# A change to a kernel

A Trainium2 kernel in raw Bass. Each change is traced through the code before it is run; then its result is given, and at the end why.

## The inputs

From the reference program:

~~~python
kernel_name = 'mk_adj_resnorm_d4_adj_r2_8a01af'
~~~

The reference program's inputs, by name, type and shape:

~~~text
x: float32 [128, 64, 256]
adj: int32 [64, 64]
L0_gnn_W_heads: float32 [4, 256, 256]
L0_gnn_a_heads: float32 [4, 512]
L0_gnn_W_out: float32 [1024, 256]
L0_gnn_a_out: float32 [512]
L0_gnn_w1: float32 [256, 256]
L0_gnn_b1: float32 [256]
L0_gnn_w2: float32 [256, 256]
L0_gnn_b2: float32 [256]
L0_gnn_ln_gamma: float32 [256]
L0_gnn_ln_beta: float32 [256]
L1_gnn_Wq: float32 [256, 256]
L1_gnn_bq: float32 [256]
L1_gnn_Wk: float32 [256, 256]
L1_gnn_bk: float32 [256]
L1_gnn_Wv: float32 [256, 256]
L1_gnn_bv: float32 [256]
L1_gnn_Wo: float32 [256, 256]
L1_gnn_bo: float32 [256]
L2_gnn_W: float32 [256, 512]
L2_gnn_b: float32 [256]
L3_gnn_W: float32 [256, 128]
L3_gnn_a: float32 [2, 128, 1]
~~~

## The kernel

This version passes the check below. Parts that the changes do not touch are left out, as marked.

~~~python
from contextlib import ExitStack
import concourse.bass as bass
from concourse import mybir
F32 = mybir.dt.float32
F32R = mybir.dt.float32r
F16 = mybir.dt.float16
I32 = mybir.dt.int32
ALU = mybir.AluOpType
ACT = mybir.ActivationFunctionType
AX_X = mybir.AxisListType.X
P = 128
NODES = 64
D = 256
C = D // P
T = 2
G = T * P
H0 = 4
H1 = 8
HC = 4
DH = D // H1
D3 = 128
BIG = -(2.0 ** 100)
EPS = 1e-5
MAGIC = float(0x5F3759DF)
ORDER = "FL" * 25
def take(first, later):
    at, done = {"F": 0, "L": 0}, {"F": 0, "L": 0}
    stream = {"F": first, "L": later}
    for k in ORDER:
        at[k] += 1
        while done[k] < at[k]:
            done[k] = next(stream[k], 99)
    assert min(done.values()) == 99, done
def alone(parts):
    for _ in parts:
        pass
class Banks:
    def __init__(self, tensor, full, free, uses):
        self.tensor, self.full, self.free, self.uses = tensor, full, free, uses
        self.n = len(full)
    def per_group(self, b):
        return (self.uses - b + self.n - 1) // self.n
    def bank(self, u):
        return self.tensor[:, u % self.n, :]
    def before(self, g, u):
        return g * self.per_group(u % self.n) + u // self.n + 1
    def acquire(self, pe, g, u):
        pe.wait_ge(self.free[u % self.n], self.before(g, u))
    def arrived(self, eng, g, u):
        eng.wait_ge(self.full[u % self.n], self.before(g, u))
    def evacuated(self, eng, g, u):
        eng.wait_ge(self.free[u % self.n], self.before(g, u) + 1)
    def filled(self, ins, u):
        ins.then_inc(self.full[u % self.n], 1)
    def release(self, ins, u):
        ins.then_inc(self.free[u % self.n], 1)
class Chain:
    def __init__(self, eng, sem, per_group):
        self.eng, self.sem, self.per_group = eng, sem, per_group
    def start(self, g):
        self.base, self.n = g * self.per_group, 0
    def add(self, ins):
        self.n += 1
        ins.then_inc(self.sem, 1)
    def link(self, ins):
        self.add(ins)
        self.eng.wait_ge(self.sem, self.base + self.n)
    def end(self):
        assert self.n == self.per_group, (self.n, self.per_group)
def build_program(nc, io):
    groups = io["x"].shape[0] // G
    with ExitStack() as ctx:
        def sb(name, shape, dt):
            return ctx.enter_context(nc.sbuf_tensor(name, shape, dt))
        def sem(name):
            return ctx.enter_context(nc.semaphore(name))
        def pair(name, shape):
            return sb(name + "_hi", shape, F32R), sb(name + "_lo", shape, F32R)
# ... lines 79 to 88 left out
        same = sb("same_graph", [P, P], F32R)
        mask0 = sb("mask0", [P, NODES], F32R)
        mask1 = sb("mask1", [P, NODES], F32)
# ... lines 92 to 108 left out
        at = [0]
        def w32(*shape):
            n = 1
            for s in shape:
                n *= s
            v = work[:, at[0]:at[0] + n]
            at[0] += n
            if len(shape) == 2:
                v = v.rearrange("p (a b) -> p a b", a=shape[0])
            if len(shape) == 3:
                v = v.rearrange("p (a b c) -> p a b c", a=shape[0], b=shape[1])
            return v
# ... lines 121 to 140 left out
        sc = w32(T * H1, NODES)
# ... lines 142 to 172 left out
        def rpair(name, shape):
            return sb(name + "_hi", shape, F32R), sb(name + "_lo", shape, F32R)
# ... lines 175 to 196 left out
        qt = rpair("qt", [P, C, G])
        kt = rpair("kt", [P, C, G])
        kd = rpair("k_diag", [P, C, T, HC, P])
# ... lines 200 to 206 left out
        dg3 = [kt[s][:, 0, 0:T * NODES] for s in range(2)]
        pt3 = [kt[s][:, 1, 0:T * P].rearrange("p (t n) -> p t n", t=T) for s in range(2)]
        pb3 = [pb1[s][:, 0, 0:T, :] for s in range(2)]
        psum_a = ctx.enter_context(nc.psum_tensor("psum_a", [P, 4, 512], F32))
        psum_b = ctx.enter_context(nc.psum_tensor("psum_b", [P, 4, 512], F32))
        A = Banks(psum_a, [sem(f"a_full{i}") for i in range(4)], [sem(f"a_free{i}") for i in range(4)], 19)
        B = Banks(psum_b, [sem(f"b_full{i}") for i in range(4)], [sem(f"b_free{i}") for i in range(4)], 26)
# ... lines 214 to 263 left out
        v_lo = sem("v_lo")
        kd_loaded = sem("kd_loaded")
        s_ready = sem("s_ready")
        s_exp = sem("s_exp")
# ... lines 268 to 285 left out
        out_rows = io["out"].rearrange("(g t p) n -> g p t n", t=T, p=P)
        def bc(v, shape):
            return v.broadcast_to(shape)
        def col(v):
            return v.rearrange("p (n a) -> p n a", a=1)
        def row(name):
            return io[name].rearrange("(a n) -> a n", a=1)
        def own_heads(eng, copy, g, n):
            t, c = n // C, n % C
            u = 9 + 2 * n
            B.arrived(eng, g, u)
            for h in range(HC):
                last = copy(ot1[32 * h:32 * h + 32, c, t * P:t * P + P], B.bank(u)[32 * h:32 * h + 32, h * P:h * P + P])
            B.release(last, u)
        RAW0, RAW1 = 6, 7
        block = ctx.enter_context(nc.Block())
        @block.sync
        def _(sp):
            def first(*pairs):
                for dst, src in pairs:
                    sp.dma_start(dst, src).then_inc(raw_loaded, 16)
            first((raw_wh, io["w_heads"].rearrange("h (c p) n -> p h c n", p=P)),
                  (raw_wo, io["w_out"].rearrange("(k p) n -> p k n", p=P)),
                  (raw_w3, io["w3"].rearrange("(c p) n -> p c n", p=P)),
                  (raw_a, io["a_heads"].rearrange("(a h) (k n) -> a h k n", a=1, k=2).broadcast_to([P, H0, 2, D])),
                  (raw_ao, io["a_out"].rearrange("(a k n) -> a k n", a=1, k=2).broadcast_to([P, 2, D])),
                  (raw_a3, io["a3"].rearrange("(a k) n -> a k n", a=1).broadcast_to([P, 2, D3])))
            sp.wait_ge(set_act, 6)
            sp.wait_ge(set_dve, 6)
            first((raw_wp[:, 0], io["wqT"].rearrange("(c p) n -> p c n", p=P)),
                  (raw_wp[:, 1], io["wkT"].rearrange("(c p) n -> p c n", p=P)),
                  (raw_wp[:, 2], io["wvT"].rearrange("(c p) n -> p c n", p=P)),
                  (raw_wp[:, 3], io["woT"].rearrange("(c p) n -> p c n", p=P)),
                  (raw_wf[:, 0], io["w1"].rearrange("(c p) n -> p c n", p=P)),
                  (raw_wf[:, 1], io["w2"].rearrange("(c p) n -> p c n", p=P)),
                  (raw_wm, io["wmT"].rearrange("(k c p) n -> p k c n", k=2, p=P)))
            sp.wait_ge(set_act, 9)
            sp.wait_ge(set_dve, 9)
            def rows(g, first=False):
                if not first:
                    sp.wait_ge(x_split, 5 * g)
                sp.dma_start(x_in, x_rows[g]).then_inc(x_loaded, 16)
                sp.dma_start(xt_in, x_cols[g]).then_inc(x_loaded, 16)
            def keys(g):
                for s in range(2):
                    if s == 0:
                        sp.wait_ge(k_hi, g + 1)
                    else:
                        B.evacuated(sp, g, 1)
                    for h in range(HC):
                        rows = slice(32 * h, 32 * h + 32)
                        sp.dma_start(kd[s][rows, :, :, h, :].bitcast(F32),
                                     kt[s][rows].rearrange("p c (t n) -> p c t n", t=T).bitcast(F32)).then_inc(kd_loaded, 16)
            def store(g):
                sp.wait_ge(res_ready, g + 1)
                sp.dma_start(out_rows[g], res).then_inc(stored, 16)
            sp.sem_inc(stored, 16)
            rows(0, first=True)
            rows(1)
            keys(0)
            with sp.Fori(0, groups - 2) as g:
                rows(g + 2)
                store(g)
                keys(g + 1)
            store(groups - 2)
            keys(groups - 1)
            store(groups - 1)
            sp.wait_ge(stored, 16 * groups + 16)
        @block.gpsimd
        def _(pool):
            po = nc.gpsimd
            for dst, src in ((b2_bc[:, :], row("b2").broadcast_to([P, D])),
                             (gamma_bc[:, :], row("gamma").broadcast_to([P, D])),
                             (beta_bc[:, :], row("beta").broadcast_to([P, D])),
                             (bo_bc[:, :], row("bo").broadcast_to([P, D])),
                             (degb_bc[:, :], row("bm").broadcast_to([P, D])),
                             (adj_i[0:NODES, :], io["adj"]), (adj_i[NODES:P, :], io["adj"]),
                             (adjt_i[0:NODES, :], io["adjT"]), (adjt_i[NODES:P, :], io["adjT"])):
                pool.dma_start(dst, src).then_inc(const_loaded, 16)
            for n, (dst, src) in enumerate(((b1c, "b1"), (bqc, "bq"), (bkc, "bk"), (bvc, "bv"))):
                pool.dma_start(dst[:, :], io[src]).then_inc(const_loaded, 16)
            po.memset(wide, 0.0).then_inc(pool_set, 1)
            po.memset(eye2[:, :], 0.0).then_inc(pool_set, 1)
            po.memset(same[:, :].bitcast(F32), 0.0).then_inc(pool_set, 1)
            po.memset(adj_t[:, :].bitcast(F32), 0.0).then_inc(pool_set, 1)
            for t in (*pb, *pb1, *kd):
                v = t[tuple([slice(None)] * len(t.shape))]
                po.memset(v.bitcast(F32) if t.dtype == F32R else v, 0.0).then_inc(pool_set, 1)
            pool.wait_ge(pool_set, 10)
            po.affine_select(out=wide, in_=wide, compare_op=ALU.not_equal, fill=1.0, base=0,
                             pattern=[[-1, P]], channel_multiplier=1).then_inc(pool_set, 1)
            po.affine_select(out=eye2[:, :], in_=eye2[:, :], compare_op=ALU.not_equal, fill=1.0, base=0,
                             pattern=[[-1, NODES]], channel_multiplier=1).then_inc(pool_set, 1)
            pool.wait_ge(pool_set, 12)
            po.affine_select(out=eye2[:, :], in_=eye2[:, :], compare_op=ALU.not_equal, fill=1.0, base=-NODES,
                             pattern=[[-1, NODES]], channel_multiplier=1).then_inc(pool_set, 1)
            po.memset(three_halves[:, :], 1.5).then_inc(pool_set, 1)
            po.tensor_copy(ident[:, :], wide).then_inc(pool_set, 1)
            po.tensor_copy(ident16[:, :], wide).then_inc(pool_set, 1)
            pool.wait_ge(pool_set, 16)
            pool.wait_ge(const_loaded, 16 * 13)
            pool.wait_ge(set_dve, 16)
            def newton(nr, variance, n_ready, steps, n0):
                v, q, y = nr[:, 0, :], nr[:, 1, :], nr[:, 3, :]
                pool.wait_ge(variance, n_ready)
                n = 0
                for _ in range(3):
                    for o, a, b, op in ((q, y, y, ALU.mult), (q, q, v, ALU.mult),
                                        (q, q, three_halves[:, 0:1].broadcast_to([P, T]), ALU.add), (y, y, q, ALU.mult)):
                        po.tensor_tensor(o, a, b, op).then_inc(steps, 1)
                        n += 1
                        if n < 12:
                            pool.wait_ge(steps, n0 + n)
            def l0(g, first=False):
                if not first:
                    pool.wait_ge(x1_ready, g)
                pool.wait_ge(x_loaded, 32 * g + 32)
                po.tensor_tensor(x_beta, x_in, bc(beta_bc[:, :].rearrange("p (a n) -> p a n", a=1), [P, T, D]),
                                 ALU.add).then_inc(x_split, 1)
                po.tensor_scalar(xt[0][:, :, :], xt_in, 1.0, None, ALU.mult).then_inc(x_split, 1)
# ... lines 406 to 411 left out
                for s, v in enumerate((fsm_hi, fsm_lo)):
                    po.tensor_tensor(dg[s].rearrange("p (a n) -> p a n", n=NODES),
                                     bc(col(v[:, :, :].bitcast(F32).rearrange("p t h -> p (t h)")), [P, T * H0, NODES]),
                                     bc(eye2[:, :].rearrange("p (a n) -> p a n", a=1), [P, T * H0, NODES]),
                                     ALU.mult).then_inc(diag_ready, 1)
                yield 1
                pool.wait_ge(row_max_ready, g + 1)
                po.tensor_tensor(lg, lg, bc(col(rmax[:, 0, :]), [P, T * H0, NODES]), ALU.subtract).then_inc(logits_ready, 1)
                yield 2
                pool.wait_ge(row_sum_ready, g + 1)
                po.tensor_tensor(pr, lg, bc(col(rden[:, 0, :]), [P, T * H0, NODES]), ALU.mult).then_inc(prob_ready, 1)
                yield 8
                for h in range(H0):
# ... lines 425 to 441 left out
            def l13(g):
                pool.wait_ge(x1_ready, g + 1)
                po.tensor_tensor(x1b, x1, bc(bo_bc[:, :].rearrange("p (a n) -> p a n", a=1), [P, T, D]),
                                 ALU.add).then_inc(x1b_ready, 1)
                yield 4
                pool.wait_ge(s_sum_ready, g + 1)
                po.tensor_tensor(sc, sc, bc(col(sden[:, 0, :]), [P, T * H1, NODES]), ALU.mult).then_inc(s_prob, 1)
                yield 11
                newton(nr1, b_variance, 3 * g + 1, b_newton, 36 * g)
                yield 12
                pool.wait_ge(x16_hi, 2 * g + 1)
                po.tensor_tensor(x16[:, 1], x2, x16[:, 0], ALU.subtract).then_inc(x16_lo, 1)
                po.tensor_tensor(x2b, x2, bc(degb_bc[:, :].rearrange("p (a n) -> p a n", a=1), [P, T, D]),
                                 ALU.add).then_inc(x1b_ready, 1)
                yield 15
# ... lines 457 to 461 left out
                newton(nr1, b_variance, 3 * g + 3, b_newton, 36 * g + 24)
            alone(l0(0, first=True))
            with pool.Fori(1, groups) as g:
                take(l0(g), l13(g - 1))
            alone(l13(groups - 1))
        @block.scalar
        def _(act):
# ... lines 469 to 482 left out
            def softmax_parts(eng, g, logits, ready, exp_done, n=1, scale=1.0):
                eng.wait_ge(ready, n * g + n)
                sc_.activation(logits, logits, ACT.Exp, scale=scale).then_inc(exp_done, 1)
            def high(g, src, dst, ready, done):
                act.wait_ge(ready, g + 1)
                sc_.activation(dst[0:NODES, :, 0:NODES], src[0:NODES], ACT.Copy).then_inc(done, 1)
                sc_.activation(dst[NODES:P, :, NODES:P], src[NODES:P], ACT.Copy).then_inc(done, 1)
# ... lines 490 to 507 left out
                def elu_exp(n, u):
                    A.arrived(act, g, u)
                    if n >= 2:
                        A.evacuated(act, g, 8 + n - 2)
                    sc_.activation(ex[n % 2], A.bank(u).rearrange("p (c n) -> p c n", c=C), ACT.Exp).then_inc(ex_ready, 1)
                def elu_high(n, u, dst):
                    A.evacuated(act, g, u)
                    sc_.activation(dst, hf[n % 2], ACT.Copy).then_inc(ht_hi, 1)
# ... lines 516 to 550 left out
            def cols(g, n, u):
                B.arrived(act, g, u)
                B.release(sc_.activation(xt1[:, :, :, :].rearrange("p s c n -> p (s c n)"),
                                         B.bank(u).bitcast(F16), ACT.Copy), u)
            def l13(g):
# ... lines 556 to 568 left out
                for q, (a, b) in enumerate(((0, NODES), (NODES, P))):
                    sc_.activation(pb1[0][a:b, :, :, a:b].rearrange("p t h n -> p (t h) n"), sc[a:b], ACT.Copy).then_inc(s_ph, 1)
                yield 6
                def turned(n):
                    B.arrived(act, g, 8 + 2 * n)
                    if n >= 2:
                        B.arrived(act, g, 9 + 2 * (n - 2))
                    B.release(sc_.activation(pt1[:, n % 2], B.bank(8 + 2 * n).bitcast(F16).rearrange("p (s n) -> p s n", s=2),
                                             ACT.Copy), 8 + 2 * n)
# ... lines 578 to 620 left out
        def _(dve):
# ... lines 622 to 655 left out
            ve.tensor_scalar(mask0[:, :], adj_f[:, :], 0.0, BIG, ALU.is_le, ALU.mult).then_inc(set_dve, 1)
            ve.tensor_scalar(mask1[:, :], adj_f[:, :], 0.0, BIG, ALU.is_equal, ALU.mult).then_inc(set_dve, 1)
            ve.tensor_copy(adj_t[0:NODES, 0:NODES], adjt_i[0:NODES, :]).then_inc(set_dve, 1)
            ve.tensor_copy(adj_t[NODES:P, NODES:P], adjt_i[NODES:P, :]).then_inc(set_dve, 1)
# ... lines 660 to 685 left out
            def norm_apply(src, dst, mv, nr, steps, n, add):
                dve.wait_ge(steps, n)
                for t in range(T):
                    add[t](ve.tensor_scalar(dst[:, t, :], src[:, t, :], mv[:, 0, t:t + 1], nr[:, 3, t:t + 1],
                                            ALU.subtract, ALU.mult))
            def leaky_max(ch, e, mx, slope, last=None):
                if slope is not None:
                    ch.link(ve.scalar_tensor_tensor(e, e, slope, e, ALU.mult, ALU.max))
                ins = ve.tensor_reduce(mx, e, AX_X, ALU.max)
                if last is None:
                    ch.link(ins)
                else:
                    ins.then_inc(last, 1)
            def soft_logits(ch, e, mx, slope, done):
                leaky_max(ch, e, mx, slope)
                ve.tensor_tensor(e, e, bc(col(mx), list(e.shape)), ALU.subtract).then_inc(done, 1)
            def inverse_sum(ch, e, dn, ok=False, last=None):
                ch.link(ve.tensor_reduce(dn, e, AX_X, ALU.add))
                if ok:
                    ch.link(ve.tensor_scalar(dn, dn, row_ok[:, 0:1], None, ALU.mult))
                ins = ve.reciprocal(dn, dn)
                if last is None:
                    ch.link(ins)
                else:
                    ins.then_inc(last, 1)
            def soft_probs(ch, e, pr_, dn, done):
                inverse_sum(ch, e, dn)
                ve.tensor_tensor(pr_, e, bc(col(dn), list(e.shape)), ALU.mult).then_inc(done, 1)
            def low(pr_, hi, lo, done):
                for a, b in ((0, NODES), (NODES, P)):
                    ve.tensor_tensor(lo[a:b, :, a:b], pr_[a:b], hi[a:b, :, a:b], ALU.subtract).then_inc(done, 1)
            def l0(g):
                ch = ca
                ca.start(g)
                A.arrived(dve, g, 0)
                A.release(ve.tensor_copy(f_raw, A.bank(0)[:, 0:16 * T].rearrange("p (t n) -> p t n", t=T)), 0)
                A.evacuated(dve, g, 0)
                ch.link(ve.tensor_tensor(f_sum, f_raw[:, :, 0:8], f_raw[:, :, 8:16], ALU.add))
                ch.link(ve.tensor_copy(fsm_hi[:, :, :], f_sum[:, :, H0:2 * H0]))
                ve.tensor_tensor(fsm_lo[:, :, :], f_sum[:, :, H0:2 * H0], fsm_hi[:, :, :].bitcast(F32),
                                 ALU.subtract).then_inc(scores_ready, 1)
                yield 1
                A.arrived(dve, g, 1)
                for t in range(T):
                    last = ve.tensor_tensor(lg[:, t * H0:(t + 1) * H0, :],
                                            A.bank(1)[:, t * H0 * NODES:(t + 1) * H0 * NODES].rearrange("p (h n) -> p h n", h=H0),
                                            bc(col(f_sum[:, t, 0:H0]), [P, H0, NODES]), ALU.add)
                    if t < T - 1:
                        ch.add(last)
                A.release(last, 1)
                A.evacuated(dve, g, 1)
                leaky_max(ch, lg, rmax[:, 0, :], 0.01, row_max_ready)
                yield 2
# ... lines 739 to 745 left out
                for t in range(T):
                    for c in range(C):
                        u = 4 + C * t + c
                        dve.wait_ge(zt_hi, 4 * g + C * t + c + 1)
                        A.release(ve.tensor_tensor(zt[1][:, c, :, t * P:t * P + P],
                                                   A.bank(u).rearrange("p (h n) -> p h n", h=H0),
                                                   zt[0][:, c, :, t * P:t * P + P].bitcast(F32), ALU.subtract), u)
                    yield 6 + t
                def elu(n, u):
                    dve.wait_ge(ex_ready, 5 * g + n + 1)
                    ch.link(ve.tensor_scalar(ex[n % 2], ex[n % 2], 1.0, -1.0, ALU.min, ALU.add))
                    if n >= 2:
                        dve.wait_ge(ht_lo, 5 * g + n - 1)
                    A.release(ve.scalar_tensor_tensor(hf[n % 2], A.bank(u).rearrange("p (c n) -> p c n", c=C), 0.0,
                                                      ex[n % 2], ALU.max, ALU.add), u)
                for h in range(H0):
                    elu(h, 8 + h)
                    yield 8 + h
                for t in range(T):
                    dve.wait_ge(wh2_hi, T * g + t + 1)
                    ch.add(ve.tensor_copy(g2[:, t, :], A.bank(12 + t)[:, D:D + 2]))
                    A.release(ve.tensor_tensor(wh2[1][:, t, :], A.bank(12 + t)[:, 0:D + 2],
                                               wh2[0][:, t, :].bitcast(F32), ALU.subtract), 12 + t)
                    yield 12 + t
                A.evacuated(dve, g, 13)
                ch.link(ve.tensor_copy(fsm_hi[:, 0, 0:T], g2[:, :, 1]))
                ch.link(ve.tensor_tensor(fsm_lo[:, 0, 0:T], g2[:, :, 1], fsm_hi[:, 0, 0:T].bitcast(F32), ALU.subtract))
                for s, v in enumerate((fsm_hi, fsm_lo)):
                    ve.tensor_tensor(dg2[s].rearrange("p (a n) -> p a n", n=NODES),
                                     bc(col(v[:, 0, 0:T].bitcast(F32)), [P, T, NODES]),
                                     bc(eye2[:, :].rearrange("p (a n) -> p a n", a=1), [P, T, NODES]),
                                     ALU.mult).then_inc(diag2_ready, 1)
                e2 = lg[:, 0:T, :]
                A.arrived(dve, g, 14)
                A.release(ve.tensor_tensor(e2, A.bank(14)[:, 0:T * NODES].rearrange("p (t n) -> p t n", t=T),
                                           bc(g2[:, :, 0:1], [P, T, NODES]), ALU.add), 14)
                A.evacuated(dve, g, 14)
                soft_logits(ch, e2, rmax[:, 0, 0:T], 0.01, logits2_ready)
                yield 14
                dve.wait_ge(exp2_ready, g + 1)
                soft_probs(ch, e2, pr[:, 0:T, :], rden[:, 0, 0:T], prob2_ready)
                yield 15
                dve.wait_ge(prob2_ready, g + 1)
                dve.wait_ge(ph2_ready, 2 * g + 2)
                low(pr[:, 0:T, :], pb2[0], pb2[1], pl2_ready)
                yield 18
                elu(4, 16)
                yield 20
                A.arrived(dve, g, 18)
                A.release(ve.tensor_tensor(y0, A.bank(18).rearrange("p (t n) -> p t n", t=T),
                                           bc(b2_bc[:, :].rearrange("p (a n) -> p a n", a=1), [P, T, D]), ALU.add), 18)
                A.evacuated(dve, g, 18)
                norm_stats(ch, y0, st0, mv0, nr0, a_variance)
                yield 22
                norm_apply(y0, z0, mv0, nr0, a_newton, 24 * g + 12, [ch.add, ch.link])
                ch.link(ve.tensor_tensor(z0, z0, bc(gamma_bc[:, :].rearrange("p (a n) -> p a n", a=1), [P, T, D]), ALU.mult))
                ch.link(ve.tensor_tensor(z0, z0, x_beta, ALU.add))
                norm_stats(ch, z0, st0, mv0, nr0, a_variance)
                yield 24
                norm_apply(z0, x1, mv0, nr0, a_newton, 24 * g + 24, [ch.add, lambda i: i.then_inc(x1_ready, 1)])
                ca.end()
            def l13(g):
                ch = cb
                cb.start(g)
                for u, dst, bias, hi in ((1, kt, bkc, k_hi), (2, qt, bqc, q_hi)):
                    dve.wait_ge(hi, g + 1)
                    for c in range(C):
                        last = ve.scalar_tensor_tensor(dst[1][:, c, :], B.bank(u)[:, c * G:(c + 1) * G], bias[:, c:c + 1],
                                                       dst[0][:, c, :].bitcast(F32), ALU.add, ALU.subtract)
                    B.release(last, u)
                dve.wait_ge(v_hi, g + 1)
                B.release(ve.tensor_tensor(vv[1][:, :, :], B.bank(3).rearrange("p (t n) -> p t n", t=T),
                                           vv[0][:, :, :].bitcast(F32), ALU.subtract), 3)
                yield 1
                for t in range(T):
                    for c in range(C):
                        u = 4 + C * t + c
                        B.arrived(dve, g, u)
                        s4 = B.bank(u).rearrange("p (h n) -> p h n", h=HC)
                        for a, b in ((0, NODES), (NODES, P)):
                            k0 = t * H1 + c * HC
                            last = ve.tensor_tensor(sc[a:b, k0:k0 + HC, :], s4[a:b, :, a:b],
                                                    bc(mask1[a:b, :].rearrange("p (a n) -> p a n", a=1), [NODES, HC, NODES]),
                                                    ALU.add)
                            if a == 0:
                                ch.add(last)
                        B.release(last, u)
                    yield 2 + t
                for u in range(4, 8):
                    B.evacuated(dve, g, u)
                soft_logits(ch, sc, smax[:, 0, :], None, s_ready)
                yield 4
                dve.wait_ge(s_exp, g + 1)
                inverse_sum(ch, sc, sden[:, 0, :], ok=True, last=s_sum_ready)
                yield 5
                dve.wait_ge(s_prob, g + 1)
                dve.wait_ge(s_ph, 2 * g + 2)
                for a, b in ((0, NODES), (NODES, P)):
                    ve.tensor_tensor(pb1[1][a:b, :, :, a:b].rearrange("p t h n -> p (t h) n"), sc[a:b],
                                     pb1[0][a:b, :, :, a:b].rearrange("p t h n -> p (t h) n"), ALU.subtract).then_inc(s_pl, 1)
                yield 6
                for n in range(T * C):
                    if n % C:
                        own_heads(dve, ve.tensor_copy, g, n)
                    yield 7 + n
                dve.wait_ge(o_hi, g + 1)
                for c in range(C):
                    last = ve.scalar_tensor_tensor(o1[1][:, c, :], ot1[:, c, :], bvc[:, c:c + 1],
                                                   o1[0][:, c, :].bitcast(F32), ALU.add, ALU.subtract)
                last.then_inc(o_lo, 1)
                dve.wait_ge(x1b_ready, 2 * g + 1)
                B.arrived(dve, g, 16)
                B.release(ve.tensor_tensor(y1, B.bank(16).rearrange("p (t n) -> p t n", t=T), x1b, ALU.add), 16)
                B.evacuated(dve, g, 16)
                norm_stats(ch, y1, st1, mv1, nr1, b_variance)
                yield 12
                norm_apply(y1, x2, mv1, nr1, b_newton, 36 * g + 12, [ch.add, lambda i: i.then_inc(xs_ready, 1)])
                yield 13
                dve.wait_ge(mj_hi, g + 1)
                B.release(ve.tensor_tensor(mj[1], B.bank(19).rearrange("p (t n) -> p t n", t=T),
                                           mj[0].bitcast(F32), ALU.subtract), 19)
                yield 14
                B.arrived(dve, g, 20)
                B.evacuated(dve, g, 18)
                B.release(ve.tensor_tensor(y1, B.bank(20).rearrange("p (t n) -> p t n", t=T), t1, ALU.add), 20)
                B.evacuated(dve, g, 20)
                dve.wait_ge(x1b_ready, 2 * g + 2)
                ch.link(ve.tensor_tensor(y1, y1, x2b, ALU.add))
                norm_stats(ch, y1, st1, mv1, nr1, b_variance)
                yield 16
                norm_apply(y1, x3, mv1, nr1, b_newton, 36 * g + 24, [ch.add, lambda i: i.then_inc(xs_ready, 1)])
                yield 17
                B.arrived(dve, g, 22)
                B.release(ve.tensor_copy(h3, B.bank(22)[:, 0:T * (D3 + 2)].rearrange("p (t n) -> p t n", t=T)), 22)
                B.evacuated(dve, g, 22)
                ch.link(ve.tensor_copy(fsm3_hi[:, :], h3[:, :, D3 + 1]))
                ch.link(ve.tensor_tensor(fsm3_lo[:, :], h3[:, :, D3 + 1], fsm3_hi[:, :].bitcast(F32), ALU.subtract))
                for s, v in enumerate((fsm3_hi, fsm3_lo)):
                    ve.tensor_tensor(dg3[s].rearrange("p (a n) -> p a n", n=NODES), bc(col(v[:, :].bitcast(F32)), [P, T, NODES]),
                                     bc(eye2[:, :].rearrange("p (a n) -> p a n", a=1), [P, T, NODES]),
                                     ALU.mult).then_inc(diag3_ready, 1)
                dve.wait_ge(h3_hi, g + 1)
                ch.link(ve.tensor_tensor(h3r[1], h3[:, :, 0:D3], h3r[0].bitcast(F32), ALU.subtract))
                yield 18
                B.arrived(dve, g, 23)
                B.release(ve.tensor_tensor(lg3, B.bank(23)[:, 0:T * NODES].rearrange("p (t n) -> p t n", t=T),
                                           bc(h3[:, :, D3:D3 + 1], [P, T, NODES]), ALU.add), 23)
                B.evacuated(dve, g, 23)
                soft_logits(ch, lg3, m3[:, 0, :], 0.2, logits3_ready)
                yield 19
# ... lines 896 to 902 left out
                ch.add(ve.tensor_tensor(y1[:, :, D3:D], h3[:, :, 0:D3], x3[:, :, D3:D], ALU.add))
                B.arrived(dve, g, 25)
                B.release(ve.tensor_tensor(y1[:, :, 0:D3], B.bank(25)[:, 0:T * D3].rearrange("p (t n) -> p t n", t=T),
                                           x3[:, :, 0:D3], ALU.add), 25)
                B.evacuated(dve, g, 25)
                norm_stats(ch, y1, st1, mv1, nr1, b_variance)
                yield 24
# ... lines 910 to 912 left out
            alone(l0(0))
            with dve.Fori(1, groups) as g:
                take(l0(g), l13(g - 1))
            alone(l13(groups - 1))
        @block.tensor
        def _(pe):
            te = nc.tensor
            def mm3(out, lhs, rhs, start, stop):
                te.matmul(out, lhs[0], rhs[0], start=start, stop=False)
                te.matmul(out, lhs[0], rhs[1], start=False, stop=False)
                return te.matmul(out, lhs[1], rhs[0], start=False, stop=stop)
            pe.wait_ge(set_dve, 16)
            pe.wait_ge(pool_set, 16)
            def l0(g):
                pe.wait_ge(x_split, 5 * g + 3)
                A.acquire(pe, g, 0)
                for t in range(T):
                    o = A.bank(0)[:, 16 * t:16 * t + 16]
                    cs = slice(t * P, t * P + P)
                    for c in range(C):
                        if c == C - 1:
                            for k in range(C):
                                te.matmul(o[:, 0:8], xt[1][:, k, cs], wa[:, k, 0, :], start=False, stop=False)
                        last = te.matmul(o, xt[0][:, c, cs], wa[:, c, :, :].rearrange("p s n -> p (s n)"),
                                         start=(c == 0), stop=(c == C - 1))
                A.filled(last, 0)
                yield 1
                pe.wait_ge(diag_ready, 2 * g + 2)
                A.acquire(pe, g, 1)
                te.matmul(A.bank(1), same[:, :], dg[0], start=True, stop=False)
                te.matmul(A.bank(1), same[:, :], dg[1], start=False, stop=False)
                A.filled(te.matmul(A.bank(1).rearrange("p (a n) -> p a n", n=NODES), ident[:, :],
                                   bc(mask0[:, :].rearrange("p (a n) -> p a n", a=1), [P, T * H0, NODES]),
                                   start=False, stop=True), 1)
                yield 4
                pe.wait_ge(ph_ready, 2 * g + 2)
                pe.wait_ge(pl_ready, 2 * g + 2)
                for t in range(T):
                    A.acquire(pe, g, 2 + t)
                    o = A.bank(2 + t).bitcast(F16)
                    for s in range(2):
                        for h in range(H0):
                            k = (s * H0 + h) * P
                            last = te.transpose(o[:, k:k + P], pb[s][:, t * H0 + h, :], ident16[:, :])
                    A.filled(last, 2 + t)
                yield 5
                pe.wait_ge(x_split, 5 * g + 5)
                for t in range(T):
                    A.evacuated(pe, g, 2 + t)
                    for c in range(C):
                        u = 4 + C * t + c
                        A.acquire(pe, g, u)
                        A.filled(mm3(A.bank(u), [xn[s][:, t, c * P:c * P + P] for s in range(2)],
                                     [pt0[:, s, t, :] for s in range(2)], True, True), u)
                    yield 6 + t
                for u in range(4, 8):
                    A.evacuated(pe, g, u)
                for h in range(H0):
                    u = 8 + h
                    A.acquire(pe, g, u)
                    for oc in range(C):
                        for c in range(C):
                            last = mm3(A.bank(u)[:, oc * G:oc * G + G],
                                       [wh[s][:, h, c, oc * P:oc * P + P] for s in range(2)],
                                       [zt[s][:, c, h, :] for s in range(2)], c == 0, c == C - 1)
                    A.filled(last, u)
                    yield 8 + h
                for t in range(T):
                    u = 12 + t
                    A.acquire(pe, g, u)
                    for k in range(H0 * C):
                        if t == 0 and k % C == 0:
                            pe.wait_ge(ht_lo, 5 * g + k // C + 1)
                        last = mm3(A.bank(u)[:, 0:D + 2], [ht[s][:, k, t * P:t * P + P] for s in range(2)],
                                   [wo[s][:, k, :] for s in range(2)], k == 0, k == H0 * C - 1)
                    A.filled(last, u)
                    yield 12 + t
                pe.wait_ge(diag2_ready, 2 * g + 2)
                A.acquire(pe, g, 14)
                o = A.bank(14)[:, 0:T * NODES]
                te.matmul(o, same[:, :], dg2[0], start=True, stop=False)
                te.matmul(o, same[:, :], dg2[1], start=False, stop=False)
                A.filled(te.matmul(o.rearrange("p (a n) -> p a n", n=NODES), ident[:, :],
                                   bc(mask0[:, :].rearrange("p (a n) -> p a n", a=1), [P, T, NODES]),
                                   start=False, stop=True), 14)
                yield 16
                pe.wait_ge(ph2_ready, 2 * g + 2)
                pe.wait_ge(pl2_ready, 2 * g + 2)
                A.acquire(pe, g, 15)
                o = A.bank(15).bitcast(F16)
                for s in range(2):
                    for t in range(T):
                        k = (s * T + t) * P
                        last = te.transpose(o[:, k:k + P], pb2[s][:, t, :], ident16[:, :])
                A.filled(last, 15)
                yield 17
                A.evacuated(pe, g, 15)
                A.evacuated(pe, g, 13)
                A.acquire(pe, g, 16)
                for c in range(C):
                    for t in range(T):
                        k = c * G + t * P
                        last = mm3(A.bank(16)[:, k:k + P], [wh2[s][:, t, c * P:c * P + P] for s in range(2)],
                                   [pt2[s][:, t, :] for s in range(2)], True, True)
                A.filled(last, 16)
                yield 19
                pe.wait_ge(ht_lo, 5 * g + 5)
                A.acquire(pe, g, 17)
                for oc in range(C):
                    for c in range(C):
                        last = mm3(A.bank(17)[:, oc * G:oc * G + G], [wf[s][:, 0, c, oc * P:oc * P + P] for s in range(2)],
                                   [ott[s][:, c, :] for s in range(2)], c == 0, c == C - 1)
                A.filled(last, 17)
                yield 20
                pe.wait_ge(hid_lo, g + 1)
                A.acquire(pe, g, 18)
                for t in range(T):
                    o = A.bank(18)[:, t * D:t * D + D]
                    cs = slice(t * P, t * P + P)
                    for c in range(C):
                        if c == C - 1:
                            for k in range(C):
                                for s in range(2):
                                    te.matmul(o[:, k * P:k * P + P], ott[s][:, k, cs], ident[:, :], start=False, stop=False)
                        last = mm3(o, [hdt[s][:, c, cs] for s in range(2)], [wf[s][:, 1, c, :] for s in range(2)],
                                   c == 0, c == C - 1)
                A.filled(last, 18)
            def cols(g, n, u):
                if n == 0:
                    pe.wait_ge(x1_16hi, g + 1)
                    pe.wait_ge(x1_16lo, g + 1)
                else:
                    pe.wait_ge(x16_hi, 2 * g + n)
                    pe.wait_ge(x16_lo, 2 * g + n)
                src = x16a if n == 0 else x16
                B.acquire(pe, g, u)
                o = B.bank(u).bitcast(F16)
                for s in range(2):
                    for c in range(C):
                        for t in range(T):
                            k = (s * C + c) * G + t * P
                            last = te.transpose(o[:, k:k + P], src[:, s, t, c * P:c * P + P], ident16[:, :])
                B.filled(last, u)
                B.evacuated(pe, g, u)
            def rows(u, w, n, t0=0):
                for t in range(T):
                    for c in range(C):
                        last = mm3(B.bank(u)[:, t * n:t * n + n], [xt1[:, s, c, t * P:t * P + P] for s in range(2)],
                                   [w[s][:, c, :] for s in range(2)], c == 0, c == C - 1)
                B.filled(last, u)
            def l13(g):
                cols(g, 0, 0)
                for u, m in ((1, 1), (2, 0)):
                    B.acquire(pe, g, u)
                    for oc in range(C):
                        for c in range(C):
                            last = mm3(B.bank(u)[:, oc * G:oc * G + G], [wp[s][:, m, c, oc * P:oc * P + P] for s in range(2)],
                                       [xt1[:, s, c, :] for s in range(2)], c == 0, c == C - 1)
                    B.filled(last, u)
                B.acquire(pe, g, 3)
                rows(3, [wp[s][:, 2] for s in range(2)], D)
                yield 1
                B.evacuated(pe, g, 2)
                pe.wait_ge(kd_loaded, 128 * g + 128)
                for t in range(T):
                    for c in range(C):
                        u = 4 + C * t + c
                        B.acquire(pe, g, u)
                        B.filled(mm3(B.bank(u), [qt[s][:, c, t * P:t * P + P] for s in range(2)],
                                     [kd[s][:, c, t, :, :].rearrange("p h n -> p (h n)") for s in range(2)], True, True), u)
                    yield 2 + t
                yield 6
                pe.wait_ge(s_ph, 2 * g + 2)
                pe.wait_ge(s_pl, 2 * g + 2)
                def turn(n):
                    t, c = n // C, n % C
                    u = 8 + 2 * n
                    B.acquire(pe, g, u)
                    o = B.bank(u).bitcast(F16)
                    for s in range(2):
                        for h in range(HC):
                            k = (s * HC + h) * P
                            last = te.transpose(o[:, k:k + P], pb1[s][:, t, c * HC + h, :], ident16[:, :])
                    B.filled(last, u)
                def values(n):
                    t, c = n // C, n % C
                    u = 9 + 2 * n
                    B.acquire(pe, g, u)
                    B.evacuated(pe, g, u - 1)
                    B.filled(mm3(B.bank(u), [vv[s][:, t, c * P:c * P + P] for s in range(2)],
                                 [pt1[:, n % 2, s, :] for s in range(2)], True, True), u)
                turn(0)
                for n in range(T * C):
                    if n + 1 < T * C:
                        turn(n + 1)
                    values(n)
                    yield 7 + n
                pe.wait_ge(o_lo, g + 1)
                B.acquire(pe, g, 16)
                for t in range(T):
                    for c in range(C):
                        last = mm3(B.bank(16)[:, t * D:t * D + D], [o1[s][:, c, t * P:t * P + P] for s in range(2)],
                                   [wp[s][:, 3, c, :] for s in range(2)], c == 0, c == C - 1)
                B.filled(last, 16)
                yield 13
                cols(g, 1, 17)
                B.acquire(pe, g, 18)
                rows(18, [wm[s][:, 0] for s in range(2)], D)
                B.acquire(pe, g, 19)
                rows(19, [wm[s][:, 1] for s in range(2)], D)
                yield 14
                B.evacuated(pe, g, 19)
                B.acquire(pe, g, 20)
                for s in range(2):
                    last = te.matmul(B.bank(20), adj_t[:, :], mj[s].rearrange("p t n -> p (t n)"), start=(s == 0), stop=(s == 1))
                B.filled(last, 20)
                yield 17
                cols(g, 2, 21)
                B.acquire(pe, g, 22)
                rows(22, [w3[s][:, :, :] for s in range(2)], D3 + 2)
                yield 18
                pe.wait_ge(diag3_ready, 2 * g + 2)
                B.acquire(pe, g, 23)
                o = B.bank(23)[:, 0:T * NODES]
                te.matmul(o, same[:, :], dg3[0], start=True, stop=False)
                te.matmul(o, same[:, :], dg3[1], start=False, stop=False)
                B.filled(te.matmul(o.rearrange("p (a n) -> p a n", n=NODES), ident[:, :],
                                   bc(mask0[:, :].rearrange("p (a n) -> p a n", a=1), [P, T, NODES]),
                                   start=False, stop=True), 23)
                yield 21
                pe.wait_ge(ph3_ready, 2 * g + 2)
                pe.wait_ge(pl3_ready, 2 * g + 2)
                B.acquire(pe, g, 24)
                o = B.bank(24).bitcast(F16)
                for s in range(2):
                    for t in range(T):
                        k = (s * T + t) * P
                        last = te.transpose(o[:, k:k + P], pb3[s][:, t, :], ident16[:, :])
                B.filled(last, 24)
                yield 22
                B.evacuated(pe, g, 24)
                B.acquire(pe, g, 25)
                for t in range(T):
                    last = mm3(B.bank(25)[:, t * D3:t * D3 + D3], [pt3[s][:, t, :] for s in range(2)],
                               [h3r[s][:, t, :] for s in range(2)], True, True)
                B.filled(last, 25)
            alone(l0(0))
            with pe.Fori(1, groups) as g:
                take(l0(g), l13(g - 1))
            alone(l13(groups - 1))
def kernel(x, adj, L0_gnn_W_heads, L0_gnn_a_heads, L0_gnn_W_out, L0_gnn_a_out, L0_gnn_w1, L0_gnn_b1, L0_gnn_w2,
           L0_gnn_b2, L0_gnn_ln_gamma, L0_gnn_ln_beta, L1_gnn_Wq, L1_gnn_bq, L1_gnn_Wk, L1_gnn_bk, L1_gnn_Wv,
# ... lines 1165 to 1169 left out
    def lay(a):
        return _np.ascontiguousarray(a)
    def cols(b):
        return lay(_np.reshape(b, (2, 128)).T)
# ... lines 1174 to 1185 left out
    io = {n: nc.dram_tensor(n + "_dram", a.shape, _mybir.dt.from_np(a.dtype), kind="ExternalInput").ap()
          for n, a in arrays.items()}
    io["out"] = nc.dram_tensor("out_dram", rows.shape, _mybir.dt.float32, kind="ExternalOutput").ap()
# ... lines 1189 to 1192 left out
~~~

## The check

Each version is built for the chip and then run in the instruction-level simulator with its race detector on. The run must end, and the outputs must be finite and agree with the reference within bounds. A version can fail by a data race, a semaphore race, a deadlock, NaN or inf, wrong values, a read of memory that it has not written, or a refusal by the build. The simulator fills memory that was never written with NaN and refuses most reads of bytes that still belong to an earlier tile.

## Change 1, to the kernel above

~~~diff
--- before.py
+++ after.py
@@ -342,13 +342,10 @@
             sp.sem_inc(stored, 16)
             rows(0, first=True)
             rows(1)
-            keys(0)
             with sp.Fori(0, groups - 2) as g:
                 rows(g + 2)
                 store(g)
-                keys(g + 1)
             store(groups - 2)
-            keys(groups - 1)
             store(groups - 1)
             sp.wait_ge(stored, 16 * groups + 16)
         @block.gpsimd
@@ -817,20 +814,20 @@
                 B.release(ve.tensor_tensor(vv[1][:, :, :], B.bank(3).rearrange("p (t n) -> p t n", t=T),
                                            vv[0][:, :, :].bitcast(F32), ALU.subtract), 3)
                 yield 1
-                for t in range(T):
-                    for c in range(C):
-                        u = 4 + C * t + c
-                        B.arrived(dve, g, u)
-                        s4 = B.bank(u).rearrange("p (h n) -> p h n", h=HC)
-                        for a, b in ((0, NODES), (NODES, P)):
-                            k0 = t * H1 + c * HC
-                            last = ve.tensor_tensor(sc[a:b, k0:k0 + HC, :], s4[a:b, :, a:b],
-                                                    bc(mask1[a:b, :].rearrange("p (a n) -> p a n", a=1), [NODES, HC, NODES]),
-                                                    ALU.add)
-                            if a == 0:
-                                ch.add(last)
-                        B.release(last, u)
-                    yield 2 + t
+                by_head = sc.rearrange("p (m h) n -> p m h n", h=HC)
+                for h in range(HC):
+                    u = 4 + h
+                    B.arrived(dve, g, u)
+                    s4 = B.bank(u).rearrange("p (m n) -> p m n", m=T * C)
+                    for a, b in ((0, NODES), (NODES, P)):
+                        last = ve.tensor_tensor(by_head[a:b, :, h, :], s4[a:b, :, a:b],
+                                                bc(mask1[a:b, :].rearrange("p (a n) -> p a n", a=1), [NODES, T * C, NODES]),
+                                                ALU.add)
+                        if a == 0:
+                            ch.add(last)
+                    B.release(last, u)
+                    if h % 2:
+                        yield 2 + h // 2
                 for u in range(4, 8):
                     B.evacuated(dve, g, u)
                 soft_logits(ch, sc, smax[:, 0, :], None, s_ready)
@@ -1073,14 +1070,18 @@
                 rows(3, [wp[s][:, 2] for s in range(2)], D)
                 yield 1
                 B.evacuated(pe, g, 2)
-                pe.wait_ge(kd_loaded, 128 * g + 128)
-                for t in range(T):
-                    for c in range(C):
-                        u = 4 + C * t + c
-                        B.acquire(pe, g, u)
-                        B.filled(mm3(B.bank(u), [qt[s][:, c, t * P:t * P + P] for s in range(2)],
-                                     [kd[s][:, c, t, :, :].rearrange("p h n -> p (h n)") for s in range(2)], True, True), u)
-                    yield 2 + t
+                B.evacuated(pe, g, 1)
+                for h in range(HC):
+                    u = 4 + h
+                    part = slice(32 * h, 32 * h + 32)
+                    B.acquire(pe, g, u)
+                    for m in range(T * C):
+                        t, c = m // C, m % C
+                        last = mm3(B.bank(u)[:, m * P:m * P + P], [qt[s][part, c, t * P:t * P + P] for s in range(2)],
+                                   [kt[s][part, c, t * P:t * P + P] for s in range(2)], True, True)
+                    B.filled(last, u)
+                    if h % 2:
+                        yield 2 + h // 2
                 yield 6
                 pe.wait_ge(s_ph, 2 * g + 2)
                 pe.wait_ge(s_pl, 2 * g + 2)
~~~

### Trace

1. Hunks in order.
   - SP: the three `keys(...)` calls go, so nothing increments `kd_loaded`, nothing copies `kt` into `kd`, and SP no longer waits on `k_hi` or on B use 1.
   - DVE `l13`: score banks u=4..7 are read per head instead of per (t,c). The `sc` writes go through the view `by_head`.
   - PE `l13`: the `kd_loaded` wait becomes `B.evacuated(pe, g, 1)`. Scores become K=32 matmuls on `qt`/`kt` partitions 32h..32h+31, with head h in bank u=4+h at columns m*128.

2. Arithmetic. The old operand `kd[s][rows, :, :, h, :]` held `kt` on rows 32h..32h+31 and the pool memset's zeros elsewhere, so column block h summed only those 32 rows. The new block (h, m=2t+c) sums the same 32 rows of `qt[s][part, c, t*P:...]` and `kt[s][part, c, t*P:...]`.
   - The old destination index was t*8+c*4+h. The new view "p (m h) n" gives 4m+h = 8t+4c+h, which is equal.
   - First trip h=0, m=0: index 0. Middle h=2, m=1 (t=0, c=1): old 0+4+2=6, new 6. Last h=3, m=3: old 8+4+3=15, new 15.
   - The view has 4*4=16 rows, matching `sc = w32(T * H1, NODES)`.

3. Shapes. Each matmul has K=32, M=128, N=128 and writes 128 fp32 columns. Four blocks make 512 columns, exactly one 2 KiB bank. On DVE, `by_head[a:b, :, h, :]`, `s4[a:b, :, a:b]` and the mask broadcast are all [64,4,64]. There is one PSUM input and one SBUF input, both starting at partition 0 or 64, so the operands are legal.

4. Are operands starting at partitions 32, 64 and 96 legal for TensorE? Both operands use the same `part`, and the Trainium skill's TensorE page gives slices at 32i:32i+32 as row tiles, with 96 allowed, and measures four K=32 tiles together. It does not say whether float32r has a further limit on such a tile. That remains a small risk of refusal.

5. Can different row tiles meet in one bank? The PSUM page of the Trainium skill warns that two row tiles writing one bank × quadrant collide. Use 4+h lies in bank (4+h)%4 = h, so row tiles 0, 32, 64 and 96 use banks 0, 1, 2 and 3.
   - Before them, full-height writes used u=0..3. `B.acquire(pe, g, u)` waits for each release: bank 0 needs 7g+2, bank 1 7g+2, bank 2 6g+2, bank 3 6g+2.
   - After them, `turn(0)` acquires u=8 only once u=4 is released, and the later uses follow likewise. Interleaved `l0` work writes `psum_a`. Closed by the acquires.

6. Does `start=True` for each m damage a neighbour? It clears the bits of the whole bank, but the three matmuls of block m-1 are already issued, and matmuls complete in program order. Data stays, and every block uses its own columns. No group remains open, so nothing is lost.

7. Who orders the `kt` reads now? ACT raises `k_hi` for `kt[0]`. DVE does `dve.wait_ge(hi, g + 1)`, writes `kt[1]` for c=0 and c=1, then `B.release(last, u)` on u=1.
   - PE waits `B.evacuated(pe, g, 1)`: free[1] >= 7g+2. For g=0 that is 2: initial 1 plus DVE's release.
   - The next increment of free[1] is the release of u=5, which PE has not yet filled, so nothing else can meet the wait.
   - `B.evacuated(pe, g, 2)` covers `qt`, and DVE releases 2 after 1. All four operands are ordered.

8. Now that PE reads `kt` directly, can something overwrite it early? `dg3` and `pt3` alias `kt[s][:, 0, ...]` and `kt[s][:, 1, ...]`.
   - DVE writes `dg3` after `B.arrived(dve, g, 22)`. PE fills use 22 after the scores in program order, so the reads have finished.
   - `pt3` must hold the transposes from use 24, later still; ACT's writing line is left out.
   - Writing the next group's `kt` needs bank use 1 of g+1, which PE fills after its score reads and its `dg3`/`pt3` reads of g. ACT's `kt` line is left out, while DVE's subtraction waits `k_hi`. No early overwrite is visible.

9. What went with the removed SP waits? `keys(g + 1)` sat behind `store(g)`, so PE's scores of g+1 indirectly followed `res_ready` of g. Does anything printed lean on that? Score writes into `sc` are on DVE, after DVE's own work for g, and the other readers of `sc` (ACT's `s_exp` and `s_ph`, Pool's `s_prob`) are waited on by DVE in g. The layout of `work` is partly left out.
   - Input loads keep `sp.wait_ge(x_split, 5 * g)`, so their safety never rested on the copies.
   - `store` keeps `res_ready`, and the final `stored` wait is 16*groups+16 with the extra `sem_inc`.

10. Counts. `ch.add` fired for a==0 over four (t,c) pairs and now fires over four heads, still 4, so `cb.end()` holds. `kd` is still memset, so `pool_set` reaches 16 as before. Each use 4..7 has one filled and one release per group. Yields are 2 at h=1 and 3 at h=3 on both engines, as before, so `take` interleaves alike.

11. Is the `sc` reduction ordered? `for u in range(4, 8): B.evacuated(dve, g, u)` waits for the second-half add of each head. The a==0 adds precede these on DVE's strict FIFO. All 16 rows by 128 partitions are written: each head writes four m rows for both halves, so no stale element reaches the maximum.

12. Deadlock? DVE releases 1, 2 and 3 before waiting for use 4. PE needs 1 and 2 before heads 0..2, and 3 only before head 3. For h=3 DVE waits on u=7 after releasing u=3. There is no cycle, and no printed line waits on `kd_loaded` any more.

13. Weighing. No fault follows from the printed lines. The riskiest new access is PE's direct read of `kt[s][part, ...]`, closed by `B.evacuated(pe, g, 1)`; the row-tile bank hazard is closed by u = 4 + h giving each tile its own bank. What remains is a possible build refusal of float32r row tiles and the lines left out. The forecast is a pass.

Verdict before the run: it passes the check (chance of passing: 87 in 100).

### Result

The version passed the check.

## Why change 1 passed

A near version failed with a data race:

~~~text
PsumBankConflict: PSUM bank conflict (core 0): PE WRITE(psum_b) and the earlier PE WRITE(psum_b) both use PSUM bank 4, partitions 0-31, and nothing orders them: the earlier instruction is PE instruction #244 and engine PE is only synchronized with PE instructions through #226. PSUM collision: two Tensor Engine matmuls from different row tiles (stationary operands at SBUF partitions 0 and 32, tiling mode 32x128) write the same PSUM bank quadrant (partitions 0-127 and 0-127) without ordering. The PE array runs different row tiles of one tiling mode concurrently; on trn2 this is NRT error 1004 (PSUM_COLLISION) at 4 or more fp32 columns per matmul and silently wrong sums at 1-2 columns.
[cut]
~~~

From that version to this one (the hunks that bear on the fault; one other is left out):

~~~diff
--- before.py
+++ after.py
@@ -818,18 +815,18 @@
                                            vv[0][:, :, :].bitcast(F32), ALU.subtract), 3)
                 yield 1
-                for t in range(T):
-                    for c in range(C):
-                        u = 4 + C * t + c
-                        B.arrived(dve, g, u)
-                        s4 = B.bank(u).rearrange("p (h n) -> p h n", h=HC)
-                        for a, b in ((0, NODES), (NODES, P)):
-                            k0 = t * H1 + c * HC
-                            last = ve.tensor_tensor(sc[a:b, k0:k0 + HC, :], s4[a:b, :, a:b],
-                                                    bc(mask1[a:b, :].rearrange("p (a n) -> p a n", a=1), [NODES, HC, NODES]),
-                                                    ALU.add)
-                            if a == 0:
-                                ch.add(last)
-                        B.release(last, u)
-                    yield 2 + t
+                by_head = sc.rearrange("p (m h) n -> p m h n", h=HC)
+                for h in range(HC):
+                    u = 4 + h
+                    B.arrived(dve, g, u)
+                    s4 = B.bank(u).rearrange("p (m n) -> p m n", m=T * C)
+                    for a, b in ((0, NODES), (NODES, P)):
+                        last = ve.tensor_tensor(by_head[a:b, :, h, :], s4[a:b, :, a:b],
+                                                bc(mask1[a:b, :].rearrange("p (a n) -> p a n", a=1), [NODES, T * C, NODES]),
+                                                ALU.add)
+                        if a == 0:
+                            ch.add(last)
+                    B.release(last, u)
+                    if h % 2:
+                        yield 2 + h // 2
                 for u in range(4, 8):
                     B.evacuated(dve, g, u)
@@ -1074,14 +1071,16 @@
                 yield 1
                 B.evacuated(pe, g, 2)
-                for t in range(T):
-                    for c in range(C):
-                        u = 4 + C * t + c
-                        B.acquire(pe, g, u)
-                        for h in range(HC):
-                            part = slice(32 * h, 32 * h + 32)
-                            last = mm3(B.bank(u)[:, h * P:h * P + P], [qt[s][part, c, t * P:t * P + P] for s in range(2)],
-                                       [kt[s][part, c, t * P:t * P + P] for s in range(2)], True, True)
-                        B.filled(last, u)
-                    yield 2 + t
+                B.evacuated(pe, g, 1)
+                for h in range(HC):
+                    u = 4 + h
+                    part = slice(32 * h, 32 * h + 32)
+                    B.acquire(pe, g, u)
+                    for m in range(T * C):
+                        t, c = m // C, m % C
+                        last = mm3(B.bank(u)[:, m * P:m * P + P], [qt[s][part, c, t * P:t * P + P] for s in range(2)],
+                                   [kt[s][part, c, t * P:t * P + P] for s in range(2)], True, True)
+                    B.filled(last, u)
+                    if h % 2:
+                        yield 2 + h // 2
                 yield 6
                 pe.wait_ge(s_ph, 2 * g + 2)
~~~

The scores now run as K=32 matmuls on four row tiles, partitions 0, 32, 64 and 96. The easiest way to break them was to let two row tiles write one PSUM bank with nothing between. `u = 4 + h` keeps it right: `bank(u)` takes `u % 4`, so heads 0 to 3 go to B banks 0, 1, 2 and 3. All four `m` blocks in one bank share one `part`.

Full-height uses stay apart through `B.acquire`. Use 4 needs free[0] at 7g+2, after use 0 is released; use 8 needs 7g+3, after use 4 is released.

The near version chose `u = 4 + C * t + c` and looped `for h in range(HC)` inside it, so one bank took all four row tiles. Its message names stationary operands at partitions 0 and 32 writing one bank, "nothing orders them". These are likely heads 0 and 1 of use 4.

The PE hunk moves the head to the outer loop. The DVE hunk reads in that layout, with index 4m+h equal to the old t*8+c*4+h.

The rule, that different row tiles may not write one bank at the same time, is in the message and in the Trainium skill's PSUM page. Program order on one engine does not lift it.

The trace in hindsight. The forecast was right. Step 5 decided it: head h sits alone in bank h, and the acquires separate the full-height writes before and after; the near version's message confirms that hazard. The recounted numbers hold: 7, 7, 6 and 6 uses per group, free[1] at 7g+2, `pool_set` at 16, four `ch.add` calls, yields 2 and 3.



Step 4's doubt about float32r on a 32-row tile is settled for the build and simulator; a chip run is not run. Step 8 rested partly on left-out ACT lines that write `kt` and `pt3`, and step 9 on the partly left-out layout of `work`; the pass shows no fault there in the simulated run.

To carry over. When a full-height matmul is split into K=32 row tiles, list the PSUM bank and quadrants each tile writes: tiles of one tiling mode at different SBUF start partitions that write the same quadrant need separate banks, or a wait or an explicit drain between their writes.
